# A change to a kernel

A Trainium2 kernel in raw Bass. Each change is traced through the code before it is run; then its result is given, and at the end why.

## The inputs

From the reference program:

~~~python
kernel_name = 'mk_sandwich_d2_jaxref_r4_773f9b'
~~~

The reference program's inputs, by name, type and shape:

~~~text
L0_attn_hidden_states: float32 [4, 512, 512]
L0_attn_in_proj_w: float32 [1024, 512]
L0_attn_gate_proj_w: float32 [1024, 512]
L0_attn_out_proj_w: float32 [512, 1024]
L0_attn_conv_weight: float32 [1024, 4]
L0_attn_conv_bias: float32 [1024]
L0_attn_dt_w: float32 [16, 64]
L0_attn_dt_b: float32 [16]
L0_attn_A_log: float32 [16, 64]
L0_attn_B: float32 [16, 64]
L0_attn_C: float32 [16, 64]
L0_attn_D: float32 [16, 64]
L0_ffn_gate_weight: float32 [8, 512]
L0_ffn_gate_up_weights: float32 [8, 704, 512]
L0_ffn_down_weights: float32 [8, 512, 352]
L0_ffn_shared_gate_up: float32 [1408, 512]
L0_ffn_shared_down: float32 [512, 704]
L1_attn_Wq: float32 [512, 2048]
L1_attn_Wk: float32 [512, 2048]
L1_attn_Wv: float32 [512, 2048]
L1_attn_Wa: float32 [512, 16]
L1_attn_ba: float32 [16]
L1_attn_Wb: float32 [512, 16]
L1_attn_bb: float32 [16]
L1_attn_Wg: float32 [512, 2048]
L1_attn_Wo: float32 [2048, 512]
L1_attn_qcw: float32 [2048, 4]
L1_attn_qcb: float32 [2048]
L1_attn_kcw: float32 [2048, 4]
L1_attn_kcb: float32 [2048]
L1_attn_vcw: float32 [2048, 4]
L1_attn_vcb: float32 [2048]
L1_attn_ln_w: float32 [128]
L1_attn_ln_b: float32 [128]
L1_ffn_switch_w: float32 [8, 262144]
L1_ffn_switch_b: float32 [8]
L1_ffn_w1: float32 [8, 32, 32]
L1_ffn_b1: float32 [8, 32]
L1_ffn_w2: float32 [8, 32, 32]
L1_ffn_b2: float32 [8, 32]
L1_ffn_w3: float32 [512, 512]
L1_ffn_b3: float32 [512]
~~~

## The kernel

This version passes the check below. Parts that the changes do not touch are left out, as marked.

~~~python
from contextlib import ExitStack
import concourse.bass as bass
from concourse import mybir
from concourse.alu_op_type import AluOpType as ALU
ACT = mybir.ActivationFunctionType
AX = mybir.AxisListType
F32 = mybir.dt.float32
U32 = mybir.dt.uint32
I32 = mybir.dt.int32
P = 128
DM = 512
KD = DM // P
NB = 4
SEQ = 512
TPB = SEQ // P
NT = NB * TPB
# ... lines 17 to 20 left out
NE = 8
FE = 352
FT = [(0, 128), (128, 128), (256, 96)]
NSH = 2
NX = NE + NSH
# ... lines 26 to 30 left out
BB = 32
LEVELS = [32, 64]
FH = 32
# ... lines 34 to 39 stand in the diff
        self.nc, self.io = nc, io
        self.lasting = ExitStack()
        self.waits_passed = self.lasting.enter_context(nc.semaphore("waits_passed"))
        self.phase_sems, self.retired_sems, self.cleared_sems = [], [], []
    def sem(self, name):
        self.phase_sems.append(self.nc.alloc_semaphore(name=name))
        return self.phase_sems[-1]
    def swdge_sem(self, name):
        return self.lasting.enter_context(self.nc.semaphore(name))
# ... lines 49 to 56 left out
    def sb(self, stack, name, shape, dt=F32):
        return stack.enter_context(self.nc.sbuf_tensor(name, shape, dt))
    def ps(self, stack, name, shape, dt=F32):
        return stack.enter_context(self.nc.psum_tensor(name, shape, dt))
def stand(e, passed):
    e.sem_inc(passed, 1)
def rows(dram, b):
    return dram[b].rearrange("(c p) d -> p c d", p=P)
# ... lines 65 to 86 left out
def phase_ssm(pr, con, XT, s_gu0):
    nc, io = pr.nc, pr.io
# ... lines 89 to 92 left out
    with ExitStack() as st:
        sb = lambda n, s: pr.sb(st, "a_" + n, s)
        ps = lambda n, s: pr.ps(st, "a_ps_" + n, s)
        sem = lambda n: pr.sem("a_" + n)
# ... lines 97 to 104 left out
        conv = sb("conv", [P, 2, SEQ])
# ... lines 106 to 116 left out
        ve, rt, rs = sb("ve", [P, TPB]), sb("rt", [P, TPB]), sb("rs", [P, TPB])
        pj = [ps(f"pj{i}", [P, SEQ]) for i in range(2)]
# ... lines 119 to 139 left out
        gated = sem("gated")
# ... lines 141 to 149 left out
        def _(e):
            half = INNER // 2
            e.dma_start(x[:, :, :], rows(io["x"], 0)).then_inc(x_loaded, 16)
# ... lines 153 to 157 left out
            for b in range(1, NB):
                e.wait_ge(x_normed, TPB * b)
                e.dma_start(x[:, :, :], rows(io["x"], b)).then_inc(x_loaded, 16)
            e.dma_start(s_gu0[:, :, 0:2 * FE], io["w_gu"][NE]).then_inc(shared_loaded, 16)
            e.dma_start(s_gu0[:, :, 2 * FE:2 * FE + NE], io["gate_w"]).then_inc(shared_loaded, 16)
            for b in range(NB):
# ... lines 164 to 166 left out
                e.dma_start(x[:, :, :], rows(io["x"], b)).then_inc(x_loaded, 16)
                e.wait_ge(x_new, TPB * b + TPB)
                e.dma_start(rows(io["x1"], b), x[:, :, :]).then_inc(x_stored, 16)
                e.wait_ge(x_normed, TPB * (NB + b + 1))
                e.dma_start(rows(io["xn"], b), yn[:, :, :]).then_inc(xn_stored, 16)
# ... lines 172 to 200 left out
        def _(e):
# ... lines 202 to 234 left out
            def out(b, t, lo, hi):
                if lo == 0 and b * TPB + t >= 2:
                    e.wait_ge(y_free, b * TPB + t - 1)
                for c in range(lo, hi):
                    if t == 0:
                        e.wait_ge(gated, b * CT + c + 1)
# ... lines 241 to 305 left out
        def _(e):
# ... lines 307 to 309 left out
            def turn_tile(i, c):
                e.wait_ge(turn_ready, i * TPB + c + 1)
                e.activation(XT[:, i % NB, :, c * P:(c + 1) * P], turned[:, :, :], ACT.Copy).then_inc(xt_done, 1)
# ... lines 313 to 315 left out
            def first(m):
# ... lines 317 to 326 left out
            def silu(m):
# ... lines 328 to 332 left out
                e.activation(xc[:, c, :], conv[:, c % 2, :], ACT.Silu).then_inc(silu_done, 1)
# ... lines 334 to 351 left out
            def take_y(b, t):
# ... lines 353 to 355 left out
                e.activation(y[:, t, :], yo[t % 2][:, :], ACT.Copy, scale=0.5).then_inc(y_free, 1)
# ... lines 357 to 421 left out
        def _(e):
# ... lines 423 to 488 left out
            def scan(m):
# ... lines 490 to 500 left out
                e.scalar_tensor_tensor(th[:, b % 2, c, :], th[:, b % 2, c, :], 1.0, state[:, i, :],
                                       ALU.add, ALU.mult).then_inc(gated, 1)
# ... lines 503 to 612 left out
class Routing:
    def __init__(self, pr, stack):
        sb = lambda n, s, dt: pr.sb(stack, "route_" + n, s, dt)
        self.slot = sb("slot", [P, 2, NT], U32)
# ... lines 617 to 628 stand in the diff
        sb = lambda n, s, dt=F32: pr.sb(st, "b_" + n, s, dt)
        ps = lambda n, s: pr.ps(st, "b_ps_" + n, s)
        sem = lambda n: pr.sem("b_" + n)
        shape = [P, NT, NE]
        t = route_tiles(sb, NT)
        s_gu1, s_dn = sb("s_gu1", [P, KD, 2 * FE]), sb("s_dn", [P, NSH, len(FT), DM])
        hs = [sb(f"hs{i}", [P, SEQ]) for i in range(2)]
        act = sb("act", [P, NF + NB - 1, SEQ])
# ... lines 637 to 642 left out
        tiles, ends, base = sb("tiles", [P, NE]), sb("ends", [P, NE]), sb("base", [P, NE])
# ... lines 644 to 651 left out
        u_ps = [ps(f"u{i}", [P, SEQ]) for i in range(2)]
        y_ps = [ps(f"y{i}", [P, DM]) for i in range(TPB)]
        as_tiles = lambda bank: bank[:, 0:NT * NE].rearrange("p (t e) -> p t e", e=NE)
# ... lines 655 to 663 stand in the diff
        prefer_made, routing_made = sem("prefer_made"), sem("routing_made")
        logits_ready, counts_ready = sem("logits_ready"), sem("counts_ready")
# ... lines 666 to 673 left out
        silu_done = sem("silu_done")
        act_done = sem("act_done")
# ... lines 676 to 681 stand in the diff
            e.dma_start(s_gu1[:, :, :], io["w_gu"][NE + 1]).then_inc(s_gu_loaded, 16)
            for i in range(NSH):
                e.dma_start(s_dn[:, i], io["w_dn"][NE + i]).then_inc(s_dn_loaded, 16)
            e.wait_ge(routing_made, 1)
# ... lines 686 to 698 stand in the diff
            for s, k in ((route, 1), (act_done, 2), (y_ready, TPB), (y_copied, TPB), (y_stored[0], 16), (y_stored[1], 16)):
                e.sem_inc(s, k)
# ... lines 701 to 710 left out
            with e.Fori(0, NT) as n:
# ... lines 712 to 715 left out
                stand(e, pr.waits_passed)
# ... lines 717 to 720 left out
                stand(e, pr.waits_passed)
            e.dma_start(rt.token[:, :], io["slot_token"].rearrange("(p t) o -> p (t o)", p=P)).then_inc(token_loaded, 16)
            pr.clear_retired(e)
            e.wait_ge(token_loaded, 16)
            for i in range(2):
                e.tensor_copy(rows_in.one_token[i][:, :], rt.token[:, i:i + 1]).then_inc(first_copied, 1)
            for i in range(2):
                e.wait_ge(first_copied, i + 1)
                e.indirect_dma_start(rows_in.x[i][:, :], None, io["xn"].rearrange("b s d -> (b s) d"),
                                     bass.IndirectOffsetOnAxis(rows_in.one_token[i][:, :], 0)).then_inc(rows_in.loaded[i], 16)
        @block.tensor
        def _(e):
# ... lines 733 to 738 left out
            def counts():
                e.wait_ge(chosen, 1)
                for dst, mask in ((earlier, "before"), (in_tile, "ones")):
                    mm = e.matmul(dst, con[mask][:, :], t["key"][:, :, :], start=True, stop=True)
                mm.then_inc(counts_ready, 1)
            def up(s):
                b, f = tiles_of[s]
                lo, width = FT[f % len(FT)]
                s_gu = s_gu0 if f < len(FT) else s_gu1
                e.wait_ge(act_done, s + 1)
                if 2 <= s < NB + 2:
                    e.wait_ge(rows_copied, s - 1)
                for dst, col, ready in ((g_ps, lo, g_ready), (u_ps, FE + lo, u_ready)):
                    n = width + NE if f == GATED and dst is u_ps else width
                    for k in range(KD):
                        mm = e.matmul(dst[s % 2][0:n, :], s_gu[:, k, col:col + n], XT[:, b, k, :],
                                      start=(k == 0), stop=(k == KD - 1))
                    mm.then_inc(ready, 1)
            def down(b, c, f):
                i, width = f // len(FT), FT[f % len(FT)][1]
                return e.matmul(y_ps[c][:, :], act[0:width, slot(b, f), c * P:(c + 1) * P], s_dn[0:width, i, f % len(FT), :],
                                start=(f == GATED), stop=(f == NF - 1))
            def downs(b):
                acts_before = 2 + of_batch(b)[-1]
                e.wait_ge(act_done, acts_before)
                for c in range(TPB):
                    e.wait_ge(y_copied, TPB * b + c + 1)
                    for f in [GATED] + others[:-1]:
                        down(b, c, f)
                e.wait_ge(act_done, acts_before + 1)
                for c in range(TPB):
                    down(b, c, NF - 1).then_inc(y_ready, 1)
# ... lines 771 to 775 left out
            for s in of_batch(0, 2, 4):
                up(s)
            counts()
            for s in of_batch(0, 4):
                up(s)
            e.wait_ge(s_dn_loaded, 16 * NSH)
            e.wait_ge(psum_read, 1)
            downs(0)
# ... lines 784 to 790 stand in the diff
                for s in of:
                    f = tiles_of[s][1]
                    width = FT[f % len(FT)][1]
                    e.wait_ge(g_ready, s + 1)
                    e.activation(hs[s % 2][0:width, :], g_ps[s % 2][0:width, :], ACT.Silu).then_inc(silu_done, 1)
                    if f == GATED:
                        e.wait_ge(u_ready, s + 1)
                        e.activation(gate_rows[:, s, :], u_ps[s % 2][GW:GW + NE, :], ACT.Copy).then_inc(rows_copied, 1)
            def copies(b):
                for c in range(TPB):
                    e.wait_ge(y_ready, TPB * b + c + TPB + 1)
                    e.wait_ge(y_stored[c % 2], 16 * (TPB // 2 * b + c // 2) + 16)
                    e.activation(y[c % 2][:, :], y_ps[c][:, :], ACT.Copy).then_inc(y_copied, 1)
# ... lines 804 to 808 left out
            e.preload_act_table_set("silu_and_others")
            silus(of_batch(0, 2))
# ... lines 811 to 828 stand in the diff
            m = softmax_front(e, logits, t, shape, route, 1)
            m = softmax_back(e, t, shape, route, m + 1)
# ... lines 831 to 833 left out
            def of_choice(dst, table, m):
                for k, one in enumerate(("one1", "one2")):
# ... lines 836 to 838 left out
                    e.tensor_reduce(dst[:, k, :], t["rest"][:, :, :], AX.X, ALU.add).then_inc(route, 1)
                    m += 2
                return m
            m = of_choice(rt.weight, t["score"][:, :, :], m)
            acts(of_batch(0, 2, 4))
# ... lines 844 to 854 left out
            e.tensor_copy(tiles[:, :], tiles_i[:, :]).then_inc(route, 1)
            e.wait_ge(route, m + 6)
            e.tensor_tensor_scan(ends[:, :], con["ones"][:, 0:NE], tiles[:, :], 0.0, ALU.mult, ALU.add).then_inc(route, 1)
            e.wait_ge(route, m + 7)
            e.tensor_tensor(base[:, :], ends[:, :], tiles[:, :], ALU.subtract).then_inc(route, 1)
# ... lines 860 to 864 left out
            acts(of_batch(0, 4))
# ... lines 866 to 868 left out
            e.tensor_copy(rt.slot[:, :, :], slot_f[:, :, :]).then_inc(route, 1)
            e.tensor_scalar(at_f[:, :, :], slot_f[:, :, :], float(NS), None, ALU.mult).then_inc(route, 1)
            e.wait_ge(route, m + 2)
            e.tensor_scalar(tile_i[:, :, :], rt.slot[:, :, :].bitcast(I32), P.bit_length() - 1, None, ALU.arith_shift_right).then_inc(route, 1)
# ... lines 873 to 882 left out
            e.wait_ge(route, m + 7)
            e.tensor_reduce(expert_f[:, :], passed[:, :, :], AX.X, ALU.add).then_inc(route, 1)
# ... lines 885 to 892 stand in the diff
        sb = lambda n, s, dt=F32: pr.sb(st, "x_" + n, s, dt)
        ps = lambda n, s: pr.ps(st, "x_ps_" + n, s)
        sem = lambda n: pr.sem("x_" + n)
        two = lambda make, n, s: [make(f"{n}{i}", s) for i in range(2)]
        w_dn = sb("w_dn", [P, NE, NF, DM])
        x, one_token, x_loaded = rows_in.x, rows_in.one_token, rows_in.loaded
        xT = two(sb, "xT", [P, KD, P])
        hs, act, actT = two(sb, "hs", [P, FE]), two(sb, "act", [P, FE]), two(sb, "actT", [P, NF, P])
        y = two(sb, "y", [P, DM])
# ... lines 902 to 908 stand in the diff
        gu_ready = sem("gu_ready")
        silu_done = sem("silu_done")
        act_done = sem("act_done")
# ... lines 912 to 914 left out
        y_stored = [sem("y_stored0"), sem("y_stored1")]
        block = st.enter_context(nc.Block())
        def tiles(e, each):
            each(0, 0, 0)
            with e.Fori(0, NS // 2 - 1) as p:
# ... lines 920 to 925 left out
        def _(e):
            for i in range(NE):
                e.dma_start(w_dn[:, i], io["w_dn"][i]).then_inc(dn_loaded, 16)
            def store(t, par, half):
# ... lines 930 to 938 stand in the diff
                e.sem_inc(s, k)
            def gather(t, par, half):
                e.wait_ge(xt_ready, t + 1)
                stand(e, pr.waits_passed)
                e.tensor_copy(one_token[par][:, :], rt.token[:, bass.ds(t, 1)]).then_inc(copied, 1)
                e.wait_ge(copied, t - 1)
                stand(e, pr.waits_passed)
                e.indirect_dma_start(x[par][:, :], None, io["xn"].rearrange("b s d -> (b s) d"),
                                     bass.IndirectOffsetOnAxis(one_token[par][:, :], 0)).then_inc(x_loaded[par], 16)
            with e.Fori(0, NS // 2 - 1) as p:
# ... lines 949 to 951 left out
        def _(e):
# ... lines 953 to 957 left out
            def down(t, par):
                expert = e.value_load(rt.expert[0:1, bass.ds(t, 1)], min_val=0, max_val=NE - 1)
                e.wait_ge(dn_loaded, 16 * NE)
                e.wait_ge(at_done, 2 * t + 2)
                e.wait_ge(y_copied, t + 1)
                for f, (lo, width) in enumerate(FT):
                    mm = e.matmul(y_ps[par][:, :], actT[par][0:width, f, :], w_dn[0:width, expert, f, :],
                                  start=(f == 0), stop=(f == NF - 1))
                mm.then_inc(y_ready, 1)
            def tile(t, par, half):
                expert = e.value_load(rt.expert[0:1, bass.ds(t, 1)], min_val=0, max_val=NE - 1)
                e.wait_ge(xt_done, t + 1)
                e.wait_ge(act_done, t + 1)
                for k in range(KD):
                    e.matmul(g_ps[par][:, 0:FE], xT[par][:, k, :], w_gu[:, expert, k, 0:FE], start=(k == 0), stop=(k == KD - 1))
                    mm = e.matmul(u_ps[par][:, 0:FE], xT[par][:, k, :], w_gu[:, expert, k, FE:2 * FE], start=(k == 0), stop=(k == KD - 1))
# ... lines 974 to 976 left out
                if not is_first(t):
                    down(t - 1, 1 - par)
                e.wait_ge(act_done, t + 3)
                for f, (lo, width) in enumerate(FT):
                    mm = e.transpose(at_ps[0:width, f, :], act[par][:, lo:lo + width], con["ident"][:, :])
                mm.then_inc(at_ready, 1)
            e.wait_ge(gu_loaded, 16 * NE)
            turn_rows(0, 0, 0)
            tiles(e, tile)
            down(NS - 1, 1)
        @block.scalar
        def _(e):
            e.preload_act_table_set("silu_and_others")
            def copy_xT(t, par):
                e.wait_ge(xt_ready, t + 3)
                e.activation(xT[par][:, :, :], xt_ps[:, :, :], ACT.Copy).then_inc(xt_done, 1)
            def copy_y(t, par, half):
                e.wait_ge(y_ready, t + 1)
                e.wait_ge(y_stored[par], 16 * half + 16)
                e.activation(y[par][:, :], y_ps[par][:, :], ACT.Copy).then_inc(y_copied, 1)
            def tile(t, par, half):
                e.wait_ge(gu_ready, t + 1)
                e.activation(hs[par][:, :], g_ps[par][:, 0:FE], ACT.Silu).then_inc(silu_done, 1)
# ... lines 1000 to 1004 left out
            tiles(e, tile)
            copy_y(NS - 1, 1, NS // 2 - 1)
        @block.vector
        def _(e):
            def tile(t, par, half):
                e.wait_ge(gu_ready, t + 1)
                e.wait_ge(silu_done, t + 1)
                e.tensor_tensor(act[par][:, :], hs[par][:, :], u_ps[par][:, 0:FE], ALU.mult).then_inc(act_done, 1)
                e.wait_ge(at_ready, t + 1)
                for f0, n, width in ((0, NF - 1, P), (NF - 1, 1, FT[-1][1])):
                    e.tensor_copy(actT[par][0:width, f0:f0 + n, :], at_ps[0:width, f0:f0 + n, :]).then_inc(at_done, 1)
            tiles(e, tile)
class DeltaInput:
    def __init__(self, pr, stack):
        sb = lambda n, s: pr.sb(stack, "c_" + n, s)
        self.w = {m: sb("w_" + m, [P, KD, HG * DH]) for m in "gkqv"}
        self.conv_t = [sb(f"conv_t{i}", [P, 3, HG, TAPS + 1]) for i in range(2)]
        self.heads = {m: sb(f"{m}T0", [P, HG, SEQ]) for m in "kq"}
        self.heads["v"] = sb("vT", [P, HG, SEQ])
        self.xs0 = sb("xs0", [P, KD, SEQ])
        self.conv = sb("conv", [P, 4, SEQ])
# ... lines 1026 to 1028 left out
    def slot_out(n):
        return "kqv"[n % 3] if n < 11 else "kq"[(n + 1) % 2]
    def heads_out(self, n):
# ... lines 1032 to 1042 stand in the diff
        x = [sb(f"x{i}", [P, TPB, DM]) for i in range(2)]
        y, yn, xn = sb("y", [P, TPB, DM]), sb("yn", [P, TPB, DM]), sb("xn", [P, TPB, DM])
        shared = [sb(f"shared{i}", [P, TPB, DM]) for i in range(2)]
# ... lines 1046 to 1060 left out
        pj = [pr.ps(st, f"o_ps_pj{i}", [P, SEQ]) for i in range(PJ)]
# ... lines 1062 to 1069 left out
        turn_ready, xt_done = sem("turn_ready"), sem("xt_done")
        x_stored, xt_stored = sem("x_stored"), sem("xt_stored")
        z_ready, z_done, soft_step = sem("z_ready"), sem("z_done"), sem("soft_step")
# ... lines 1073 to 1078 stand in the diff
        def _(e):
            def load(b):
                e.dma_start(shared[b % 2][:, :, :], rows(io["y_shared"], b)).then_inc(shared_loaded[b % 2], 16)
                e.dma_start(x[b % 2][:, :, :], rows(io["x1"], b)).then_inc(x_loaded[b % 2], 16)
# ... lines 1083 to 1085 left out
            e.dma_start(first.conv_t[0][:, :, :, :], io["conv_t"][0]).then_inc(taps_loaded, 16)
            e.dma_start(first.w["k"][:, :, :], io["w_k"][0]).then_inc(w_loaded["k"], 16)
            load(1)
            for m in "qv":
                e.dma_start(first.w[m][:, :, :], io["w_" + m][0]).then_inc(w_loaded[m], 16)
            for b in range(NB):
                e.wait_ge(x_new, TPB * (b + 1))
                e.dma_start(rows(io["x2"], b), x[b % 2][:, :, :]).then_inc(x_stored, 16)
                e.wait_ge(xt_done, TPB * (b + 1))
                e.dma_start(io["xt_d"][b], XT[:, b, :, :]).then_inc(xt_stored, 16)
# ... lines 1096 to 1107 stand in the diff
                if b >= 2:
                    e.wait_ge(y_done, TPB * (b - 1))
                for c in range(TPB):
                    for k in range(2):
                        n = b * TPB + c
                        e.indirect_dma_start(picked[b % 2][k][:, c, :], None, io["y_slots"].rearrange("t p d -> (t p) d"),
                                             bass.IndirectOffsetOnAxis(rt.slot[:, k, n:n + 1], 0)).then_inc(picked_loaded[b % 2][c], 16)
# ... lines 1115 to 1120 stand in the diff
                    e.wait_ge(x_normed, j + 1)
                    if j >= 2:
                        e.wait_ge(xt_done, j - 1)
# ... lines 1124 to 1126 left out
            def gate_logits(b):
                e.wait_ge(ab_loaded, 32)
                e.wait_ge(xt_done, TPB * (b + 1))
                for c in range(TPB):
                    for k in range(KD):
                        mm = e.matmul(z_ps[:, b * TPB + c, :], XT[:, b, k, c * P:(c + 1) * P], w_ab[:, k, :],
                                      start=(k == 0), stop=(k == KD - 1))
                mm.then_inc(z_ready, 1)
            def unit(u):
                m, h = "kqv"[u // HG], u % HG
                if h == 0:
                    e.wait_ge(w_loaded[m], 16)
                if u == 0:
# ... lines 1140 to 1155 stand in the diff
                    unit(3 * b + 1)
                    unit(3 * b + 2)
# ... lines 1158 to 1160 left out
            for dst, mask in zip(cum_ps, (from_middle, con["before"], con["upto"], con["ones"])):
                e.matmul(dst, mask[:, :], log_decay[:, :, :, :, :].rearrange("p g b c h -> p (g b c h)"),
# ... lines 1163 to 1169 left out
        def _(e):
            def scale(b, src, dst, mv_ready, mv, ln, rs, nb, ln_done, rstd, offset, normed):
# ... lines 1172 to 1177 left out
                for c in range(TPB):
                    e.activation(dst[:, c, :], src[:, c, :], ACT.Identity, bias=nb[:, c:c + 1], scale=rs[:, c:c + 1]).then_inc(normed, 1)
# ... lines 1180 to 1187 left out
            def take_turned(b):
                for c in range(TPB):
                    e.wait_ge(turn_ready, b * TPB + c + 1)
                    e.activation(XT[:, b, :, c * P:(c + 1) * P], turned[c % 2][:, :, :], ACT.Copy).then_inc(xt_done, 1)
            def tap(u):
# ... lines 1193 to 1196 left out
                e.activation(dest(u), pj[u % PJ][:, :], ACT.Identity, bias=first.conv_t[0][:, m, h, TAPS:TAPS + 1],
                             scale=first.conv_t[0][:, m, h, TAPS - 1:TAPS]).then_inc(tap_done, 1)
# ... lines 1199 to 1208 stand in the diff
                scale_y(b)
                tap(3 * b - 3 if b == 1 else 3 * b - 2)
# ... lines 1211 to 1230 left out
            e.activation(cum.rearrange("p i m -> p (i m)"), cum_ps[0], ACT.Copy).then_inc(cum_copied, 1)
            for i, name in enumerate(("decay_before", "decay_upto", "decay_all")):
                e.wait_ge(cum_ready, 2 if i == 0 else 4)
                e.activation(flat(tab[name]), cum_ps[i + 1], ACT.Exp).then_inc(tables_done, 1)
            e.wait_ge(rows_ready, 1)
            e.activation(cum_rows[:, :, :], turned[0][:, 0:2, :], ACT.Copy).then_inc(rows_copied, 1)
# ... lines 1237 to 1241 left out
        def _(e):
# ... lines 1243 to 1252 left out
            def sums(b):
                i = b % 2
                weight = lambda k, c: rt.weight[:, k, b * TPB + c:b * TPB + c + 1]
# ... lines 1256 to 1271 left out
            def taps(u):
                m, h = u // HG, u % HG
                e.wait_ge(tap_done, u + 1)
                for s in range(1, TAPS):
# ... lines 1276 to 1278 left out
                    e.scalar_tensor_tensor(o, pj[u % PJ][:, 0:SEQ - s], first.conv_t[0][:, m, h, TAPS - 1 - s:TAPS - s], o,
# ... lines 1280 to 1310 left out
            e.wait_ge(logs_done, 2 * NG)
            e.wait_ge(cum_copied, 1)
# ... lines 1313 to 1325 stand in the diff
def phase_delta(pr, con, XT, tab, given):
    nc, io = pr.nc, pr.io
    HC = HG * DH
# ... lines 1329 to 1340 left out
    with ExitStack() as st:
        sb = lambda n, s: pr.sb(st, "c_" + n, s)
        ps = lambda n, s: pr.ps(st, "c_ps_" + n, s)
        sem = lambda n: pr.sem("c_" + n)
        w, conv_t = given.w, given.conv_t
        in_XT = [XT[:, b, :, :].rearrange("p c (h m) -> p c h m", h=HG) for b in range(NB)]
        ln_w, ln_b = sb("ln_w", [P, DH]), sb("ln_b", [P, DH])
        xs = [given.xs0, sb("xs1", [P, KD, SEQ])]
        heads = [given.heads, {m: sb(f"{m}T1", [P, HG, SEQ]) for m in "kq"}]
        heads[1]["v"] = given.heads["v"]
        gates = [sb(f"gate{i}", [P, TPB, HG, DH]) for i in range(2)]
        conv = given.conv
        gain, before, upto, whole = ([tab[k][:, r // NB, r % NB] for r in range(NR)] for k in ("gain", "decay_before", "decay_upto", "decay_all"))
# ... lines 1354 to 1373 left out
        pj = [ps(f"pj{i}", [P, SEQ]) for i in range(2)]
# ... lines 1375 to 1377 left out
        p4 = [by_head(x) for x in pj]
# ... lines 1379 to 1385 left out
        bank_of = [[pj[(s + u + (u > HG + 1)) % 2] for u in range(CONVS)] for s in range(2)]
# ... lines 1387 to 1784 left out
        def _(e):
# ... lines 1786 to 1796 left out
            def silu(q, buf, u):
                e.wait_ge(conv_step, TAP_STEPS * (CONVS * q + u + 3))
                e.activation(heads[buf]["kqv"[u // HG]][:, u % HG, :], conv[:, u % 4, :], ACT.Silu).then_inc(silu_done, 1)
            def store(n, dst):
                e.wait_ge(ot_ready, n + 1)
                e.wait_ge(ot_stored, 16 * n + 16)
                e.activation(oT[:, :, :], d4, ACT.Copy).then_inc(ot_done, 1)
                e.wait_ge(ot_done, n + 3)
                e.dma_start(dst, oT[:, :, :]).then_inc(ot_stored, 16)
# ... lines 1806 to 1812 left out
            def keep(n):
                e.wait_ge(ahead_ready, n + 1)
                e.activation(given.kept_out(n), ahead_bank[n][:, :], ACT.Copy).then_inc(ahead_kept, 1)
            ot_round = io["ot_d"].rearrange("g b c p h m -> (g b) c p h m")
            def a_round(r, buf, half, last=False):
# ... lines 1818 to 1827 left out
                for c in range(TPB):
# ... lines 1829 to 1834 left out
                    for q in range(TPB):
                        on_q = slice(32 * q, 32 * q + 32)
                        e.activation(corners[on_q, c, :, :], negL[on_q, c, :, on_q], ACT.Copy).then_inc(corner_cut, 1)
# ... lines 1838 to 1845 left out
                for c in range(TPB - 1):
# ... lines 1847 to 1849 left out
                    e.activation(negv[:, c], t4, ACT.Copy, scale=-1.0).then_inc(v_done, 1)
# ... lines 1851 to 1854 left out
                e.activation(negv[:, TPB - 1], t4, ACT.Copy, scale=-1.0).then_inc(v_done, 1)
# ... lines 1856 to 1859 left out
                def spread(dst, src, q, done):
                    on_q = slice(32 * q, 32 * q + 32)
                    e.activation(dst[on_q, :, :, on_q].rearrange("p c h m -> p (c h) m"),
                                 src[on_q].rearrange("p c h m -> p (c h) m"), ACT.Copy).then_inc(done, 1)
# ... lines 1864 to 1869 left out
                for b, (up, down) in enumerate(zip(even_of, odd_of)):
                    e.wait_ge(zl_ready, 4 * r + b + 1)
                    e.activation(Z[down, :, :, up], z_block[b][down], ACT.Copy).then_inc(zl_done, 1)
# ... lines 1873 to 1876 left out
                e.activation(R[even_of[1], :, :, odd_of[1]], r_block[1][even_of[1]], ACT.Copy).then_inc(rb_done, 1)
# ... lines 1878 to 1880 left out
                for p in range(PAIRS):
                    e.wait_ge(tl_ready, PAIRS * r + p + 1)
                    e.activation(T[upper_half, 2 * p:2 * p + 2, :, upper_half], t_pair[p][upper_half], ACT.Copy).then_inc(tl_done, 1)
                for p in range(PAIRS):
                    e.wait_ge(zl_ready, 4 * r + 3 + p)
                    e.activation(Z[lower_half, 2 * p:2 * p + 2, :, upper_half], z_pair[p][lower_half], ACT.Copy).then_inc(zl_done, 1)
# ... lines 1887 to 1890 left out
                for c in range(TPB):
                    n = r * TPB + c
                    e.wait_ge(err_ready, n + 1)
                    e.activation(err[:, :, :], z4, ACT.Copy, scale=-1.0).then_inc(err_done, 1)
# ... lines 1895 to 2077 left out
def phase_out(pr, con, XT, given):
    nc, io = pr.nc, pr.io
# ... lines 2080 to 2082 left out
    with ExitStack() as st:
        sb = lambda n, s: pr.sb(st, "d_" + n, s)
        ps = lambda n, s: pr.ps(st, "d_ps_" + n, s)
        sem = lambda n: pr.sem("d_" + n)
# ... lines 2087 to 2142 left out
        def _(e):
# ... lines 2144 to 2170 left out
            for dst, name in ((w1, "w1"), (w2, "w2"), (b1, "b1"), (b2, "b2")):
                e.dma_start(dst[:], io[name]).then_inc(loaded, 16)
# ... lines 2173 to 2191 left out
        def _(e):
# ... lines 2193 to 2203 left out
            for n in range(AHEAD + 2, NT):
# ... lines 2205 to 2207 left out
                e.dma_start(given.heads_out(n).rearrange("p (g h) m -> p g h m", h=HG),
                            io["ot_d"].rearrange("g b c p h m -> b c p g h m")[n // TPB, n % TPB]).then_inc(heads_loaded[given.slot_out(n)], 16)
        @block.tensor
        def _(e):
            def outputs(n, of=range(NH)):
                if of[0] == 0:
                    if n >= AHEAD + 2:
                        e.wait_ge(heads_loaded[given.slot_out(n)], 16 * loads_of(n))
# ... lines 2216 to 2303 left out
        def _(e):
            def take_turned(n):
                e.wait_ge(turn_ready, n + 1)
                e.activation(XT[:, n // TPB, :, n % TPB * P:(n % TPB + 1) * P], turned[:, :, :], ACT.Copy).then_inc(xt_done, 1)
            def scale(n, dst, src, means, mv, ln_done, ln, rstd, rs, offset, nb, normed):
# ... lines 2309 to 2314 left out
                e.activation(dst, src, ACT.Identity, bias=nb[:, 0:1], scale=rs[:, 0:1]).then_inc(normed, 1)
# ... lines 2316 to 2363 left out
        def _(e):
# ... lines 2365 to 2412 left out
            def route_back(b):
# ... lines 2414 to 2418 left out
                for one, gated in (("one1", "key"), ("one2", "rest")):
                    e.tensor_tensor(t[gated][:, :, :], t[one][:, :, :], t["score"][:, :, :], ALU.mult).then_inc(route, 1)
                assert m + 2 == ROUTE_STEPS * b + ROUTE_BACK
            def choose(b):
                m = ROUTE_STEPS * b + ROUTE_BACK
                def pick(dst, table, of, step):
# ... lines 2425 to 2428 left out
                    e.tensor_reduce(dst, chosen[i][:, :, :], AX.X, ALU.add).then_inc(route, 1)
                    return step + 2
                def pick_bias(dst, table, of, step):
# ... lines 2432 to 2434 left out
                    e.tensor_reduce(dst, chosen[0][:, 0, :], AX.X, ALU.add).then_inc(route, 1)
                    return step + 2
                def by_block(dst, first, second, step):
                    e.wait_ge(route, step)
                    e.tensor_scalar(dst, t[first][:, 0, :], odd_block[:, 0:1], None, ALU.mult).then_inc(route, 1)
                    e.wait_ge(route, step + 1)
                    e.scalar_tensor_tensor(dst, t[second][:, 0, :], odd_block[:, 1:2], dst, ALU.mult, ALU.add).then_inc(route, 1)
# ... lines 2442 to 2458 left out
            def mix(b):
                for dc in range(KD):
                    e.wait_ge(o_ready, KD * b + dc + 1)
                    e.scalar_tensor_tensor(mixed[:, dc, :], o_ps[dc % 2][:, :], b2_sel[:, b:b + 1], XT[:, b, dc, :],
# ... lines 2463 to 2485 left out
            for n in range(NT):
# ... lines 2487 to 2492 left out
                elif b >= 0 and n % TPB == 2:
                    route_back(b)
                elif b >= 0 and n % TPB == 3 and n < NT - 1:
# ... lines 2496 to 2519 left out
def program(nc, io):
    for name in ("x1", "x2", "x3", "xn", "y_shared"):
        io[name] = nc.dram_tensor(name, [NB, SEQ, DM], F32).ap()
# ... lines 2523 to 2527 left out
    pr = Program(nc, io)
    with pr.lasting as lasting:
        con = constants(pr, lasting)
        XT = pr.sb(lasting, "XT", [P, NB, KD, SEQ])
        with ExitStack() as first:
# ... lines 2533 to 2546 stand in the diff
            phase_out(pr, con, XT, given)
def host_layout(d):
# ... lines 2549 to 2564 left out
    fs = NSH * FE
    gu = np.concatenate([g["L0_ffn_gate_up_weights"]] + [
        np.concatenate([sgu[i * FE:(i + 1) * FE], sgu[fs + i * FE:fs + (i + 1) * FE]])[None] for i in range(NSH)])
    o["w_gu"] = np.ascontiguousarray(gu.transpose(0, 2, 1).reshape(NX, KD, P, 2 * FE).transpose(0, 2, 1, 3))
    dn = np.concatenate([g["L0_ffn_down_weights"]] + [sdn[None, :, i * FE:(i + 1) * FE] for i in range(NSH)])
    rows_in = np.zeros((NX, len(FT) * P, DM), dn.dtype)
    rows_in[:, :FE] = dn.transpose(0, 2, 1)
    o["w_dn"] = np.ascontiguousarray(rows_in.reshape(NX, len(FT), P, DM).transpose(0, 2, 1, 3))
# ... lines 2573 to 2594 left out
    arrays, io = {}, {}
# ... lines 2596 to 2598 left out
        io[name] = nc.dram_tensor(f"in_{name}", a.shape, mybir.dt.from_np(a.dtype), kind="ExternalInput").ap()
# ... lines 2600 to 2603 left out
~~~

## The check

Each version is built for the chip and then run in the instruction-level simulator with its race detector on. The run must end, and the outputs must be finite and agree with the reference within bounds. A version can fail by a data race, a semaphore race, a deadlock, NaN or inf, wrong values, a read of memory that it has not written, or a refusal by the build. The simulator fills memory that was never written with NaN and refuses most reads of bytes that still belong to an earlier tile. The race detector takes semaphore waits and drains, with what follows from them, as order. Queue order serves between TensorE's matmuls and transposes, except in the row-tile case below; on another engine it does not order a compute instruction's write after an earlier compute instruction's read, whatever the distance. It also counts as data races, when nothing orders them, two engines on one PSUM bank and 32-partition quadrant, reads included; two matmuls from different row tiles of one tiling mode into one bank and quadrant; and two Pool instructions in which different Q7 cores both read or both write the same 16 partitions, the cores being counted from each operand's start partition. A wait on an engine's compute instruction covers its earlier compute instructions. Most reads of SBUF or PSUM bytes last written under another tensor's name are refused, padding included.

## Change 1, to the kernel above

~~~diff
--- before.py
+++ after.py
@@ -34,6 +34,9 @@
 NHF = 16
 ROUTE_FRONT, ROUTE_BACK, ROUTE_STEPS = 4, 20, 35
 Z_STEPS = 16
+GATED = len(FT) - 1
+UNGATED = [f for f in range(NSH * len(FT)) if f != GATED]
+KEPT = [NB - 2, NB - 1]
 AHEAD = 5
 class Program:
     def __init__(self, nc, io):
@@ -617,12 +620,24 @@
         self.weight = sb("weight", [P, 2, NT], F32)
         self.token = sb("token", [P, NS], U32)
         self.expert = sb("expert", [1, NS], I32)
+class KeptShared:
+    def __init__(self, XT, s_gu0):
+        tiles = XT[:, :, :, :].rearrange("p b k s -> p (b k) s")
+        self.w_dn = tiles[:, NB * KD - NSH * len(FT):, :].rearrange("p (i f) d -> p i f d", i=NSH)
+        gated = s_gu0[:, :, :].rearrange("p k f -> p (k f)")[:, 0:len(KEPT) * SEQ]
+        self.gated = gated.rearrange("p (b s) -> p b s", b=len(KEPT))
+        self.acts = tiles
+    def act(self, b, f):
+        j = KEPT.index(b)
+        if f == GATED:
+            return self.gated[:, j, :]
+        return self.acts[:, j * len(UNGATED) + UNGATED.index(f), :]
 class ExpertRows:
     def __init__(self, pr, stack):
         self.x = [pr.sb(stack, f"x_x{i}", [P, DM]) for i in range(2)]
         self.one_token = [pr.sb(stack, f"x_one_token{i}", [P, 1], U32) for i in range(2)]
         self.loaded = [pr.swdge_sem(f"x_x_loaded{i}") for i in range(2)]
-def phase_moe_shared(pr, con, XT, w_gu, gu_loaded, rt, s_gu0, rows_in):
+def phase_moe_shared(pr, con, XT, w_gu, gu_loaded, rt, s_gu0, rows_in, kept):
     nc, io = pr.nc, pr.io
     NF = NSH * len(FT)
     with ExitStack() as st:
@@ -655,9 +670,8 @@
         logits, earlier, in_tile = as_tiles(y_ps[0]), as_tiles(y_ps[1]), as_tiles(y_ps[2])
         s_gu_loaded, s_dn_loaded = sem("s_gu_loaded"), sem("s_dn_loaded")
         rows_copied = sem("rows_copied")
-        GATED = len(FT) - 1
         GW = FT[GATED][1]
-        others = [f for f in range(NF) if f != GATED]
+        others = UNGATED
         tiles_of = [(b, GATED) for b in range(NB)] + [(b, f) for b in range(NB) for f in others]
         of_batch = lambda b, lo=0, hi=NF - 1: range(NB + (NF - 1) * b + lo, NB + (NF - 1) * b + hi)
         slot = lambda b, f: NF + b - 1 if f == GATED and b > 0 else f
@@ -676,6 +690,7 @@
         y_ready = sem("y_ready")
         y_copied = sem("y_copied")
         y_stored = [sem("y_stored0"), sem("y_stored1")]
+        gated_kept = sem("gated_kept")
         block = st.enter_context(nc.Block())
         @block.sync
         def _(e):
@@ -686,13 +701,12 @@
             e.dma_start(io["slot_token"].rearrange("(p t) o -> p (t o)", p=P), no_token[:, :]).then_inc(token_cleared, 16)
             for x in range(NE):
                 e.dma_start(w_gu[:, x], io["w_gu"][x]).then_inc(gu_loaded, 16)
-            with e.Fori(0, NB) as b:
+            for b in range(NB - len(KEPT)):
                 for c in range(TPB):
                     e.wait_ge(y_copied, b * TPB + c + TPB + 1)
-                    stand(e, pr.waits_passed)
-                    e.dma_start(io["y_shared"][b].rearrange("(c p) d -> c p d", p=P)[c], y[c % 2][:, :]).then_inc(y_stored[c % 2], 16)
+                    e.dma_start(rows(io["y_shared"], b)[:, c, :], y[c % 2][:, :]).then_inc(y_stored[c % 2], 16)
             for s in y_stored:
-                e.wait_ge(s, 16 * NT // 2 + 16)
+                e.wait_ge(s, 16 * (NT - TPB * len(KEPT)) // 2 + 16)
             e.wait_ge(token_loaded, 16)
         @block.gpsimd
         def _(e):
@@ -784,7 +798,8 @@
             for b in range(1, NB):
                 for s in of_batch(b):
                     up(s)
-                downs(b)
+                if b not in KEPT:
+                    downs(b)
         @block.scalar
         def _(e):
             def silus(of):
@@ -811,18 +826,20 @@
             copies(0)
             for b in range(1, NB):
                 silus(of_batch(b))
-                copies(b)
+                if b not in KEPT:
+                    copies(b)
         @block.vector
         def _(e):
             def acts(of):
                 for s in of:
                     b, f = tiles_of[s]
                     width = FT[f % len(FT)][1]
-                    if f == 0 and b > 0:
+                    if f == 0 and b > 0 and b not in KEPT:
                         e.wait_ge(y_ready, TPB * b + TPB)
                     e.wait_ge(u_ready, s + 1)
                     e.wait_ge(silu_done, s + 1)
-                    e.tensor_tensor(act[0:width, slot(b, f), :], hs[s % 2][0:width, :], u_ps[s % 2][0:width, :], ALU.mult).then_inc(act_done, 1)
+                    dst = kept.act(b, f) if b in KEPT and f != GATED else act[:, slot(b, f), :]
+                    e.tensor_tensor(dst[0:width, :], hs[s % 2][0:width, :], u_ps[s % 2][0:width, :], ALU.mult).then_inc(act_done, 1)
             acts(range(NB + 2))
             e.wait_ge(prefer_made, NE + 2)
             e.wait_ge(logits_ready, 1)
@@ -885,8 +902,14 @@
             e.wait_ge(route, m + 8)
             e.tensor_copy(rt.expert[:, :], expert_f[0:1, :]).then_inc(route, 1)
             for b in range(1, NB):
-                acts(of_batch(b))
-def phase_moe_experts(pr, con, XT, w_gu, gu_loaded, rt, rows_in):
+                if b == NB - 1:
+                    acts(of_batch(b, 0, NF - 2))
+                    for k in KEPT:
+                        e.tensor_copy(kept.act(k, GATED)[0:GW, :], act[0:GW, slot(k, GATED), :]).then_inc(gated_kept, 1)
+                    acts(of_batch(b, NF - 2))
+                else:
+                    acts(of_batch(b))
+def phase_moe_experts(pr, con, w_gu, gu_loaded, rt, rows_in, kept):
     nc, io = pr.nc, pr.io
     NF = len(FT)
     with ExitStack() as st:
@@ -902,7 +925,7 @@
         g_ps, u_ps = two(ps, "g", [P, SEQ]), two(ps, "u", [P, SEQ])
         xt_ps, at_ps = ps("xt", [P, KD, P]), ps("at", [P, KD, P])
         y_ps = two(ps, "y", [P, DM])
-        dn_loaded = sem("dn_loaded")
+        dn_loaded, kept_loaded = sem("dn_loaded"), sem("kept_loaded")
         copied = sem("copied")
         xt_ready = sem("xt_ready")
         xt_done = sem("xt_done")
@@ -930,9 +953,12 @@
                 e.wait_ge(y_copied, t + 3)
                 stand(e, pr.waits_passed)
                 e.dma_start(io["y_slots"][t], y[par][:, :]).then_inc(y_stored[par], 16)
+            for i in range(NSH):
+                e.dma_start(kept.w_dn[:, i], io["w_dn"][NE + i]).then_inc(kept_loaded, 16)
             tiles(e, store)
             for s in y_stored:
                 e.wait_ge(s, 16 * NS // 2 + 16)
+            e.wait_ge(kept_loaded, 16 * NSH)
         @block.gpsimd
         def _(e):
             for s, k in ((xt_ready, 2), (act_done, 2), (y_copied, 2), (y_stored[0], 16), (y_stored[1], 16)):
@@ -1032,11 +1058,12 @@
         return self.heads[self.slot_out(n)][:, :, :].rearrange("p h (c m) -> p (h c) m", m=P)
     def kept_out(self, n):
         return self.conv[:, n, :] if n < 4 else self.w["g"][:, n - 4, :]
-def phase_moe_out(pr, con, XT, rt, tab, first):
+def phase_moe_out(pr, con, XT, rt, tab, first, kept):
     nc, io = pr.nc, pr.io
     T1 = TAPS - 1
     UNITS = 3 * HG
     PJ = 3
+    STAGES = 4
     with ExitStack() as st:
         sb = lambda n, s, dt=F32: pr.sb(st, "o_" + n, s, dt)
         sem = lambda n: pr.sem("o_" + n)
@@ -1073,6 +1100,8 @@
         logs_done, cum_ready, tables_done = sem("logs_done"), sem("cum_ready"), sem("tables_done")
         middle_made, cum_copied, rows_ready, rows_copied, rows_stored = sem("middle_made"), sem("cum_copied"), sem("rows_ready"), sem("rows_copied"), sem("rows_stored")
         pj_ready, tap_done, conv_step, silu_done = sem("pj_ready"), sem("tap_done"), sem("conv_step"), sem("silu_done")
+        down_ready, down_copied, down_stored = sem("down_ready"), sem("down_copied"), sem("down_stored")
+        downs = [(b, c) for b in KEPT for c in range(TPB)]
         block = st.enter_context(nc.Block())
         dest = lambda u: first.heads["kqv"[u // HG]][:, u % HG, :]
         @block.sync
@@ -1096,12 +1125,14 @@
                 if b + 2 < NB:
                     e.wait_ge(y_done, TPB * (b + 1))
                     e.wait_ge(x_stored, 16 * (b + 1))
+                    e.wait_ge(down_stored, 16 * TPB * (b + 1))
                     load(b + 2)
             e.wait_ge(rows_copied, 1)
             e.dma_start(io["cum_d"].rearrange("(i p) m -> p i m", p=P), cum_rows[:, :, :]).then_inc(rows_stored, 16)
             e.wait_ge(x_stored, 16 * NB)
             e.wait_ge(xt_stored, 16 * NB)
             e.wait_ge(rows_stored, 16)
+            e.wait_ge(down_stored, 16 * len(downs))
         @block.gpsimd
         def _(e):
             for b in range(NB):
@@ -1115,6 +1146,16 @@
             pr.clear_retired(e)
         @block.tensor
         def _(e):
+            def down(i):
+                b, c = downs[i]
+                if i >= PJ:
+                    e.wait_ge(down_copied, i - PJ + 1)
+                order = [GATED] + UNGATED
+                for f in order:
+                    width = FT[f % len(FT)][1]
+                    mm = e.matmul(pj[i % PJ][:, :], kept.act(b, f)[0:width, c * P:(c + 1) * P], kept.w_dn[0:width, f // len(FT), f % len(FT), :],
+                                  start=(f == order[0]), stop=(f == order[-1]))
+                mm.then_inc(down_ready, 1)
             def turn(b):
                 for c in range(TPB):
                     j = b * TPB + c
@@ -1140,16 +1181,22 @@
                     e.wait_ge(xt_done, TPB)
                 if u >= PJ:
                     e.wait_ge(conv_step, T1 * (u - PJ + 1))
+                elif u == 0:
+                    e.wait_ge(down_copied, len(downs))
                 for k in range(KD):
                     mm = e.matmul(pj[u % PJ][:, :], first.w[m][:, k, h * DH:(h + 1) * DH], XT[:, 0, k, :],
                                   start=(k == 0), stop=(k == KD - 1))
                 mm.then_inc(pj_ready, 1)
+            for i in range(len(downs) - 1):
+                down(i)
             for b in range(NB):
                 if b > 0:
                     unit(3 * b)
                 if b == NB - 1:
                     unit(3 * b + 1)
                 turn(b)
+                if b == 0:
+                    down(len(downs) - 1)
                 if b == 0:
                     unit(0)
                 if b < NB - 1:
@@ -1199,10 +1246,23 @@
             def silu(u):
                 e.wait_ge(conv_step, T1 * (u + 1))
                 e.activation(dest(u), dest(u), ACT.Silu).then_inc(silu_done, 1)
+            def take_down(i):
+                b, c = downs[i]
+                e.wait_ge(down_ready, i + 1)
+                if i >= STAGES:
+                    e.wait_ge(down_stored, 16 * (i - STAGES + 1))
+                e.activation(first.conv[:, i % STAGES, :], pj[i % PJ][:, :], ACT.Copy).then_inc(down_copied, 1)
+                e.wait_ge(down_copied, i + 1)
+                e.dma_start(rows(io["y_shared"], b)[:, c, :], first.conv[:, i % STAGES, :]).then_inc(down_stored, 16)
             e.preload_act_table_set("natural_log_exp_and_others")
+            for i in range(5):
+                take_down(i)
             scale_y(0)
+            take_down(5)
             scale_x(0)
+            take_down(6)
             take_turned(0)
+            take_down(7)
             for b in range(1, NB):
                 if b > 1:
                     tap(3 * b - 3)
@@ -1313,13 +1373,13 @@
             flat = lambda a: a[:, :, :, :, :].rearrange("p g b c h -> p (g b c h)")
             e.tensor_tensor(flat(tab["gain"]), flat(log_beta), cum.rearrange("p i m -> p (i m)"), ALU.subtract).then_inc(tables_done, 1)
             taps(UNITS - 1)
-def phase_moe(pr, con, XT, rt, s_gu0):
+def phase_moe(pr, con, XT, rt, s_gu0, kept):
     with ExitStack() as weights:
         w_gu = pr.sb(weights, "b_w_gu", [P, NE, KD, 2 * FE])
         gu_loaded = pr.sem("b_gu_loaded")
         rows_in = ExpertRows(pr, weights)
-        phase_moe_shared(pr, con, XT, w_gu, gu_loaded, rt, s_gu0, rows_in)
-        phase_moe_experts(pr, con, XT, w_gu, gu_loaded, rt, rows_in)
+        phase_moe_shared(pr, con, XT, w_gu, gu_loaded, rt, s_gu0, rows_in, kept)
+        phase_moe_experts(pr, con, w_gu, gu_loaded, rt, rows_in, kept)
 def gate_tables(pr, stack):
     return {k: pr.sb(stack, k + "_all", [P, NG, NB, TPB, HG]) for k in
             ("gain", "decay_before", "decay_upto", "decay_all")}
@@ -2533,14 +2593,15 @@
             rt = Routing(pr, first)
             with ExitStack() as shared:
                 s_gu0 = pr.sb(shared, "s_gu0", [P, KD, 2 * FE + NE])
+                kept = KeptShared(XT, s_gu0)
                 phase_ssm(pr, con, XT, s_gu0)
                 pr.retire_sems()
-                phase_moe(pr, con, XT, rt, s_gu0)
+                phase_moe(pr, con, XT, rt, s_gu0, kept)
             pr.retire_sems()
             given = DeltaInput(pr, first)
             with ExitStack() as tables:
                 tab = gate_tables(pr, tables)
-                phase_moe_out(pr, con, XT, rt, tab, given)
+                phase_moe_out(pr, con, XT, rt, tab, given, kept)
                 pr.retire_sems()
                 phase_delta(pr, con, XT, tab, given)
             pr.retire_sems()
~~~

### Trace

1. Hunks in order.
   - Constants: `GATED`, `UNGATED` = [0,1,3,4,5], `KEPT` = [2,3].
   - `KeptShared`: views of `XT` (16 tiles of 512 columns) and of the first 1024 columns of `s_gu0`.
   - Shared phase: `others` renamed; `gated_kept` added; the sync store loop unrolled to two batches with a smaller final count; `downs`, `copies` and one `y_ready` wait skipped for kept batches; acts of batches 2 and 3 go to `XT`; two gated copies go to `s_gu0`.
   - Experts phase: `XT` argument dropped; `kept_loaded` and two DMAs into `kept.w_dn`.
   - Output phase: `down`, `take_down`, semaphores `down_ready`, `down_copied`, `down_stored`, banks `pj[0..2]`, stages `first.conv[0..3]`, and new sync waits.
   - `phase_moe` and `program`: `kept` passed through.

2. Index layout. `kept.act(b, f)` gives tiles `j * 5 + index`: 0..4 for batch 2 and 5..9 for batch 3. `kept.w_dn` starts at 16 - 6 = 10 and takes 10..15. No overlap. The gated views take columns 0..511 and 512..1023 of `s_gu0`'s flattened 4 × 712 = 2848. In bounds.

3. Do the acts overwrite `XT` that `up` still reads? Batch 2 (tiles 0..4) covers `XT[:,0]` and `XT[:,1,0]`; batch 3 (5..9) covers the rest of `XT[:,1]` and `XT[:,2,0..1]`. Each act waits `e.wait_ge(u_ready, s + 1)`, and that wait covers the earlier PE matmuls. All gated tiles come first in `tiles_of`, then batches in order, so at the first act of batch 2 batches 0 and 1 are read, and at the first act of batch 3 batch 2 is read. That wait orders them.

4. Do the gated copies overwrite live weights? They follow `acts(of_batch(b, 0, NF - 2))`, the four tiles f = 0, 1, 3, 4 of batch 3. The only `up` left is f = 5, which reads `s_gu1`. The source `act[0:96, 7]` and `act[0:96, 8]` was written at s = 2 and 3. The Trainium skill warns that VectorE order alone does not make a read after write safe; here `up(s)` waits `act_done >= s + 1`, and VectorE then waits `u_ready`, so those writes are ordered through PE.

5. Counts in the shared phase. `y_copied` starts at 4 and gains 8; the last sync wait is 4 + 3 + 5 = 12. `y_stored` per parity is 16 + 4·16 = 80, and the final wait is 16·8//2 + 16 = 80. `downs(1)` waits `y_copied` 5..8, filled by `copies(0)`. The skipped `y_ready` wait protected `act` slots that batches 2 and 3 no longer write. `rows(...)[:, c, :]` names the same 128 DRAM rows as before. The counts balance.

6. Experts phase. `kept.w_dn[:, i]` is [128, 3, 512], matching `io["w_dn"][NE + i]`. The tiles written, 10..15, are `XT[:,2,2..3]` and `XT[:,3]`, whose last reads lie in the previous block. Sync waits `kept_loaded` at 32, the full sum of both DMAs, so that wait is unambiguous.

7. Is `s_gu0` still intact in the output phase? It is released when the `shared` stack closes, and `DeltaInput` is allocated after it. If the space is reused in order, `w["g"]` (first in "gkqv") lies over it. The printed loads in the output phase fill `k`, `q` and `v`, not `g`; `kept_out` writes `g` only in the delta phase. The bytes were written and are read as `s_gu0`. Lines 1083–1085 are left out, so the address and absence of a load there cannot be fully settled, but nothing printed overwrites it first.

8. PE and ACT in the output phase. Down 3 waits `down_copied >= 1`, down 6 waits 4, and down 7 waits 5, so each `pj` bank is empty before reuse. Unit 0 waits 8. `take_turned(0)` writes tiles 0..3, read by downs 0..3; ACT has already passed `down_ready >= 7`. `take_turned(1)` comes after `take_down(7)`, so tiles 4..7 are free. PE's `turn(0)` needs ACT after `take_down(6)`, whose matmuls precede `turn(0)`. No cycle appears.

9. The staging ring, by hand. `take_down(0)` copies into `first.conv[:, 0, :]`, waits `down_copied >= 1`, and issues its store with `.then_inc(down_stored, 16)`. The wait covers the ACT write before the DMA reads it. Trips 1, 2 and 3 do the same with stages 1, 2 and 3, and contain no wait on `down_stored`. Four stores can therefore be in flight, all incrementing one semaphore.

10. Trip 4: `if i >= STAGES: e.wait_ge(down_stored, 16 * (i - STAGES + 1))` waits for 16, then writes stage 0. Which store does 16 stand for? The intent is store 0. Each DMA's 16 comes from up to 16 engines finishing independently, so the value can be reached by shares of stores 0, 1, 2 and 3. Could the common ACT queue fix the order? The Trainium skill's DMA page says completion is not FIFO per issuing engine, and that with two DMAs in flight on one semaphore the wait can pass early; it prescribes one semaphore per in-flight slot. `down_copied` orders only each store's start, not its end. Nothing closes this question.

11. Trips 5, 6 and 7 wait for 32, 48 and 64 with several stores possibly unfinished, and have the same ambiguity. On sync, `e.wait_ge(down_stored, 16 * TPB * (b + 1))` at b = 0 waits for 64 before `load(2)`, while stores 4..7 may already be contributing; so batch 2's rows may be unfinished. At b = 1 the wait is 128, the whole sum of eight, which is unambiguous, as is the final wait. By contrast, the existing output stores use a semaphore per buffer (`y_stored[c % 2]`), and there one buffer's next store follows the wait for its previous one.

12. Weighing. Indices, counts, `XT` reuse and PSUM order hold. The gated bytes in released `s_gu0` are a lesser risk. The first firm fault is at `take_down(4)`: the wait for 16 on `down_stored` can be met by increments of different unordered stores. The overwrite of stage 0 while store 0 still reads it is its consequence. The forecast is a semaphore race, with the residual chance that the four same-queue stores are taken as finishing in order.

Verdict before the run: it fails with a semaphore race (chance of passing: 22 in 100).

### Result

The version failed with a semaphore race.

~~~text
SemaphoreRace: Activation (I-5065) waits for semaphore $244 o_down_stored >= 16, which can be met by Activation (I-5050) (incremented it to 16) and also by Activation (I-5062) (incremented it to 64): on hardware the wait may pass after either.
~~~

## Trying a fix

Step 10 found this: I-5065 is the wait for 16 in `take_down(4)`, I-5050 likely store 0 and I-5062 store 3, whose increment reaches 64. Each stage needs its own semaphore; step 11's waits in later trips and on sync need the same split.

~~~diff
--- before.py
+++ after.py
@@ -1101,5 +1101,6 @@
         middle_made, cum_copied, rows_ready, rows_copied, rows_stored = sem("middle_made"), sem("cum_copied"), sem("rows_ready"), sem("rows_copied"), sem("rows_stored")
         pj_ready, tap_done, conv_step, silu_done = sem("pj_ready"), sem("tap_done"), sem("conv_step"), sem("silu_done")
-        down_ready, down_copied, down_stored = sem("down_ready"), sem("down_copied"), sem("down_stored")
+        down_ready, down_copied = sem("down_ready"), sem("down_copied")
+        down_stored = [sem(f"down_stored{i}") for i in range(STAGES)]
         downs = [(b, c) for b in KEPT for c in range(TPB)]
         block = st.enter_context(nc.Block())
@@ -1126,5 +1127,6 @@
                     e.wait_ge(y_done, TPB * (b + 1))
                     e.wait_ge(x_stored, 16 * (b + 1))
-                    e.wait_ge(down_stored, 16 * TPB * (b + 1))
+                    for s in down_stored:
+                        e.wait_ge(s, 16 * TPB * (b + 1) // STAGES)
                     load(b + 2)
             e.wait_ge(rows_copied, 1)
@@ -1133,5 +1135,6 @@
             e.wait_ge(xt_stored, 16 * NB)
             e.wait_ge(rows_stored, 16)
-            e.wait_ge(down_stored, 16 * len(downs))
+            for s in down_stored:
+                e.wait_ge(s, 16 * len(downs) // STAGES)
         @block.gpsimd
         def _(e):
@@ -1251,8 +1254,8 @@
                 e.wait_ge(down_ready, i + 1)
                 if i >= STAGES:
-                    e.wait_ge(down_stored, 16 * (i - STAGES + 1))
+                    e.wait_ge(down_stored[i % STAGES], 16 * (i // STAGES))
                 e.activation(first.conv[:, i % STAGES, :], pj[i % PJ][:, :], ACT.Copy).then_inc(down_copied, 1)
                 e.wait_ge(down_copied, i + 1)
-                e.dma_start(rows(io["y_shared"], b)[:, c, :], first.conv[:, i % STAGES, :]).then_inc(down_stored, 16)
+                e.dma_start(rows(io["y_shared"], b)[:, c, :], first.conv[:, i % STAGES, :]).then_inc(down_stored[i % STAGES], 16)
             e.preload_act_table_set("natural_log_exp_and_others")
             for i in range(5):
~~~

Each stage's second store is issued only after ACT's wait for 16, so that 16 means the first store alone. Sync's waits for 16 and then 32 on all four cover batches 2 and 3, and the later increment follows the counted one. Three more semaphores could exceed the pool, whose allocation is not printed, and the `s_gu0` bytes may hide a fault; both seem less likely than a pass. Chance of passing: 85 in 100.

The patched version passed the check.

The pass confirms that one semaphore per stage removes the race and that the three more semaphores still fit; it was not run on a chip. No order beyond the intended waits is added: four stores may still be in flight, and nothing of the change is given up. The sync waits were patched in the same run, so no run tested them alone. The sync wait at b = 1 and the final one were already unambiguous and change only with the list. No other place needs mending.

## Why change 1 failed

The Trainium skill's DMA page gives the rule: completion is not FIFO per issuing engine, so where a wait counts only some of the DMAs in flight, each in-flight slot needs its own semaphore. Before the change the batch 2 and 3 rows left through `y[c % 2]` with `y_stored[c % 2]`, one semaphore per buffer. On a chip the shared count could harm: stage 0 may be overwritten while store 0 still reads it, giving wrong `y_shared` rows (not run).

The trace in hindsight. The forecast before the run was right, and by the reported cause. Steps 10 and 11 hold and decide it; the patched version changes the sync waits of step 11 as well.

Step 7 rested on left-out load lines and an assumed order of space reuse for the bytes of `s_gu0`. The patched version keeps that access, and its pass settles the doubt for the simulator. Step 12's residual doubt, that same-queue stores might be taken as finishing in order, is settled by the message: the checker does not take them so.

To carry over. When a change adds a ring of buffers that DMAs fill or empty, check whether several DMAs in flight increment one semaphore that is waited on at partial counts; if so, give each slot its own semaphore or wait for the whole sum of the DMAs in flight, even when one engine issues all the DMAs.
